# Reordering the top-MLP tail: layer 1 split around the last products, layer 2 looped by hidden half, finer layer 3 waits, later last band copy

A Trainium2 kernel in raw Bass, reviewed for correctness before it was run.

## The reference

~~~python
import numpy as np
import jax
import jax.numpy as jnp
def _softmax(x, axis=-1):
    return jax.nn.softmax(x, axis=axis)
def _gelu(x):
    return jax.nn.gelu(x, approximate=True)
def _silu(x):
    return jax.nn.silu(x)
def _sigmoid(x):
    return jax.nn.sigmoid(x)
def _layernorm(x, axis=-1, eps=1e-05):
    m = jnp.mean(x, axis=axis, keepdims=True)
    v = jnp.var(x, axis=axis, keepdims=True)
    return (x - m) / jnp.sqrt(v + eps)
def _scatter_add(tgt, idx, src, axis=0):
    return tgt.at[idx].add(src)
def _segment_sum(src, seg, n):
    return jax.ops.segment_sum(src, seg, n)
kernel_name = 'mk_dlrm_tower_d1_rec_r8_c0591b'
def setup_inputs(seed: int=0):
    np.random.seed(seed)
    _w = jnp.asarray
    def _rec_inputs():
        import jax
        import jax.numpy as jnp
        _tk = jax.random.key(seed)
        ids = jnp.stack([jax.random.randint(jax.random.fold_in(_tk, 200 + f), (512,), 0, v, jnp.int32) for f, v in enumerate([125000, 1000, 1000, 12500, 1000, 1000, 12500, 1250, 12500, 12500, 12500, 1000, 1250, 1000, 1000, 12500, 1000, 12500, 1250, 12500, 12500, 1250, 1000, 1000, 1000, 1000])], axis=1)
        tbl_0 = 0.05 * jax.random.normal(jax.random.fold_in(_tk, 500 + 0), (125000, 128), jnp.float32)
        tbl_1 = 0.05 * jax.random.normal(jax.random.fold_in(_tk, 500 + 1), (1000, 128), jnp.float32)
        tbl_2 = 0.05 * jax.random.normal(jax.random.fold_in(_tk, 500 + 2), (1000, 128), jnp.float32)
        tbl_3 = 0.05 * jax.random.normal(jax.random.fold_in(_tk, 500 + 3), (12500, 128), jnp.float32)
        tbl_4 = 0.05 * jax.random.normal(jax.random.fold_in(_tk, 500 + 4), (1000, 128), jnp.float32)
        tbl_5 = 0.05 * jax.random.normal(jax.random.fold_in(_tk, 500 + 5), (1000, 128), jnp.float32)
        tbl_6 = 0.05 * jax.random.normal(jax.random.fold_in(_tk, 500 + 6), (12500, 128), jnp.float32)
        tbl_7 = 0.05 * jax.random.normal(jax.random.fold_in(_tk, 500 + 7), (1250, 128), jnp.float32)
        tbl_8 = 0.05 * jax.random.normal(jax.random.fold_in(_tk, 500 + 8), (12500, 128), jnp.float32)
        tbl_9 = 0.05 * jax.random.normal(jax.random.fold_in(_tk, 500 + 9), (12500, 128), jnp.float32)
        tbl_10 = 0.05 * jax.random.normal(jax.random.fold_in(_tk, 500 + 10), (12500, 128), jnp.float32)
        tbl_11 = 0.05 * jax.random.normal(jax.random.fold_in(_tk, 500 + 11), (1000, 128), jnp.float32)
        tbl_12 = 0.05 * jax.random.normal(jax.random.fold_in(_tk, 500 + 12), (1250, 128), jnp.float32)
        tbl_13 = 0.05 * jax.random.normal(jax.random.fold_in(_tk, 500 + 13), (1000, 128), jnp.float32)
        tbl_14 = 0.05 * jax.random.normal(jax.random.fold_in(_tk, 500 + 14), (1000, 128), jnp.float32)
        tbl_15 = 0.05 * jax.random.normal(jax.random.fold_in(_tk, 500 + 15), (12500, 128), jnp.float32)
        tbl_16 = 0.05 * jax.random.normal(jax.random.fold_in(_tk, 500 + 16), (1000, 128), jnp.float32)
        tbl_17 = 0.05 * jax.random.normal(jax.random.fold_in(_tk, 500 + 17), (12500, 128), jnp.float32)
        tbl_18 = 0.05 * jax.random.normal(jax.random.fold_in(_tk, 500 + 18), (1250, 128), jnp.float32)
        tbl_19 = 0.05 * jax.random.normal(jax.random.fold_in(_tk, 500 + 19), (12500, 128), jnp.float32)
        tbl_20 = 0.05 * jax.random.normal(jax.random.fold_in(_tk, 500 + 20), (12500, 128), jnp.float32)
        tbl_21 = 0.05 * jax.random.normal(jax.random.fold_in(_tk, 500 + 21), (1250, 128), jnp.float32)
        tbl_22 = 0.05 * jax.random.normal(jax.random.fold_in(_tk, 500 + 22), (1000, 128), jnp.float32)
        tbl_23 = 0.05 * jax.random.normal(jax.random.fold_in(_tk, 500 + 23), (1000, 128), jnp.float32)
        tbl_24 = 0.05 * jax.random.normal(jax.random.fold_in(_tk, 500 + 24), (1000, 128), jnp.float32)
        tbl_25 = 0.05 * jax.random.normal(jax.random.fold_in(_tk, 500 + 25), (1000, 128), jnp.float32)
        _rk = jax.random.fold_in(_tk, 7)
        r_bottom_output = -0.000520686 + 1.00062 * jax.random.normal(jax.random.fold_in(_rk, 101), (512, 128), jnp.float32)
        W_top1 = 0.0456912 * jax.random.normal(jax.random.fold_in(_tk, 801), (479, 512), jnp.float32)
        W_top2 = 0.0441942 * jax.random.normal(jax.random.fold_in(_tk, 802), (512, 256), jnp.float32)
        W_top3 = 0.0625 * jax.random.normal(jax.random.fold_in(_tk, 803), (256, 1), jnp.float32)
        b_top1 = jnp.zeros((512,), jnp.float32)
        b_top2 = jnp.zeros((256,), jnp.float32)
        return (r_bottom_output, ids, tbl_0, tbl_1, tbl_2, tbl_3, tbl_4, tbl_5, tbl_6, tbl_7, tbl_8, tbl_9, tbl_10, tbl_11, tbl_12, tbl_13, tbl_14, tbl_15, tbl_16, tbl_17, tbl_18, tbl_19, tbl_20, tbl_21, tbl_22, tbl_23, tbl_24, tbl_25, W_top1, b_top1, W_top2, b_top2, W_top3)
    r_bottom_output, ids, tbl_0, tbl_1, tbl_2, tbl_3, tbl_4, tbl_5, tbl_6, tbl_7, tbl_8, tbl_9, tbl_10, tbl_11, tbl_12, tbl_13, tbl_14, tbl_15, tbl_16, tbl_17, tbl_18, tbl_19, tbl_20, tbl_21, tbl_22, tbl_23, tbl_24, tbl_25, W_top1, b_top1, W_top2, b_top2, W_top3 = _rec_inputs()
    def _L0_rec_setup():
        import jax, jax.numpy as jnp
        import numpy as np
        NUM_FEATURES = 27
        _TRIU_I, _TRIU_J = np.triu_indices(NUM_FEATURES, k=1)
        key = jax.random.key(seed)
        k1, k2 = jax.random.split(key)
        bottom_output = jax.random.normal(k1, (2048, 128), dtype=jnp.float32)
        embeddings = jax.random.normal(k2, (2048, 26, 128), dtype=jnp.float32)
        return {'bottom_output': bottom_output, 'embeddings': embeddings}
    _L0_rec_all = _L0_rec_setup()
    _L0_rec_in = {k: v for k, v in _L0_rec_all.items() if k in ()}
    del _L0_rec_all
    return {'r_bottom_output': r_bottom_output, 'ids': ids, 'tbl_0': tbl_0, 'tbl_1': tbl_1, 'tbl_2': tbl_2, 'tbl_3': tbl_3, 'tbl_4': tbl_4, 'tbl_5': tbl_5, 'tbl_6': tbl_6, 'tbl_7': tbl_7, 'tbl_8': tbl_8, 'tbl_9': tbl_9, 'tbl_10': tbl_10, 'tbl_11': tbl_11, 'tbl_12': tbl_12, 'tbl_13': tbl_13, 'tbl_14': tbl_14, 'tbl_15': tbl_15, 'tbl_16': tbl_16, 'tbl_17': tbl_17, 'tbl_18': tbl_18, 'tbl_19': tbl_19, 'tbl_20': tbl_20, 'tbl_21': tbl_21, 'tbl_22': tbl_22, 'tbl_23': tbl_23, 'tbl_24': tbl_24, 'tbl_25': tbl_25, 'W_top1': W_top1, 'b_top1': b_top1, 'W_top2': W_top2, 'b_top2': b_top2, 'W_top3': W_top3}
def reference(r_bottom_output, ids, tbl_0, tbl_1, tbl_2, tbl_3, tbl_4, tbl_5, tbl_6, tbl_7, tbl_8, tbl_9, tbl_10, tbl_11, tbl_12, tbl_13, tbl_14, tbl_15, tbl_16, tbl_17, tbl_18, tbl_19, tbl_20, tbl_21, tbl_22, tbl_23, tbl_24, tbl_25, W_top1, b_top1, W_top2, b_top2, W_top3):
    import jax
    import jax.numpy as jnp
    def _L0_rec_ref(bottom_output, embeddings):
        import jax, jax.numpy as jnp
        import numpy as np
        NUM_FEATURES = 27
        _TRIU_I, _TRIU_J = np.triu_indices(NUM_FEATURES, k=1)
        all_emb = jnp.concatenate([bottom_output[:, None, :], embeddings], axis=1)
        gram = jnp.einsum('bfd,bgd->bfg', all_emb, all_emb)
        return gram[:, _TRIU_I, _TRIU_J]
    e = jnp.stack([tbl_0[ids[:, 0]], tbl_1[ids[:, 1]], tbl_2[ids[:, 2]], tbl_3[ids[:, 3]], tbl_4[ids[:, 4]], tbl_5[ids[:, 5]], tbl_6[ids[:, 6]], tbl_7[ids[:, 7]], tbl_8[ids[:, 8]], tbl_9[ids[:, 9]], tbl_10[ids[:, 10]], tbl_11[ids[:, 11]], tbl_12[ids[:, 12]], tbl_13[ids[:, 13]], tbl_14[ids[:, 14]], tbl_15[ids[:, 15]], tbl_16[ids[:, 16]], tbl_17[ids[:, 17]], tbl_18[ids[:, 18]], tbl_19[ids[:, 19]], tbl_20[ids[:, 20]], tbl_21[ids[:, 21]], tbl_22[ids[:, 22]], tbl_23[ids[:, 23]], tbl_24[ids[:, 24]], tbl_25[ids[:, 25]]], axis=1)
    z = _L0_rec_ref(r_bottom_output, e)
    z = z.reshape(z.shape[0], -1)
    h = jnp.concatenate([z, r_bottom_output], axis=1)
    h = jnp.maximum(h @ W_top1 + b_top1, 0.0)
    h = jnp.maximum(h @ W_top2 + b_top2, 0.0)
    y = h @ W_top3
    return y
_drawn_inputs = setup_inputs
def setup_inputs(seed=0):
    import zlib
    import numpy as np
    out = dict(_drawn_inputs(seed))
    spreads = {'b_top1': (0.0, 0.1), 'b_top2': (0.0, 0.1)}
    factors = {}
    for name, (base, spread) in spreads.items():
        noise = np.random.default_rng([zlib.crc32(name.encode()), seed]).standard_normal(out[name].shape)
        drawn = base * np.exp(spread * noise) if base else spread * noise
        out[name] = jnp.asarray(drawn.astype(out[name].dtype))
    for name, factor in factors.items():
        out[name] = (out[name] * factor).astype(out[name].dtype)
    return out
~~~

## The kernel before

This version passed the check below.

~~~python
import concourse.bass as bass
from concourse import mybir
from contextlib import ExitStack
BATCH, DIM, TABLES = 512, 128, 26
FEATURES = TABLES + 1
SLOTS = 32
TILE = 128
TILES = BATCH // TILE
HID1, HID2 = 512, 256
TURN = 4
STRIPS = 4
STRIP_ITEMS = TILE // STRIPS
BANDS = (FEATURES - 1) // 2
FIRSTS_PER_CHUNK = 9
CHUNKS = FEATURES // FIRSTS_PER_CHUNK
CHUNK_ROWS = FIRSTS_PER_CHUNK * BANDS
BIAS_ROW = CHUNK_ROWS
PICKED = [1, 2, 4, 5, 11, 13, 14, 16, 22, 23, 24, 25]
PICKS = len(PICKED)
WHOLE = PICKS - 2
PARTS = [(i, 0, 2) for i in range(WHOLE)] + [(WHOLE, 0, 1), (WHOLE + 1, 0, 1), (WHOLE, 1, 2), (WHOLE + 1, 1, 2)]
SIDE = 256
COUPLES = PICKS // 2
GATHERED = [f for f in range(TABLES) if f not in PICKED]
ORDER = PICKED + GATHERED
PICK_ROWS = 1000
RPP = BIG_RPP = -(-PICK_ROWS // 128)
BIG_COUPLES = []
RAWS = 3
WARM_UP = 14
NARROW = (0, 1)
ACT_SHARE = {1: 2, 2: 2}
HALF = RPP // 2
FIRST_G = 1 + PICKS
TURNS = [list(range(i, min(i + TURN, FEATURES))) for i in range(FIRST_G, FEATURES, TURN)]
NT = len(TURNS)
def rpp(i):
    return BIG_RPP if i // 2 in BIG_COUPLES else RPP
def leads(i):
    return i in NARROW or i % 2 == 0
def places(i):
    half = rpp(i) // 2
    return list(range(half, rpp(i))) + list(range(1, half)) + [0]
def act_chunks(i):
    return places(i)[rpp(i) - ACT_SHARE.get(i, 1):]
def dve_chunks(i):
    return places(i)[:rpp(i) - ACT_SHARE.get(i, 1)]
def dve_onehots(i):
    return sum(len(dve_chunks(k)) for k in range(i) if leads(k))
def act_onehots(i):
    return sum(len(act_chunks(k)) for k in range(i) if leads(k))
def leader(i):
    return i if leads(i) else i - 1
AFTER_PICK = {2: [(0, 0)], 3: [(0, 1)], 4: [(0, 2)], 5: [(0, 3)], 6: [(1, 0)], 8: [(1, 1)], 9: [(1, 2)]}
TAIL_TURNS = [(1, 3), (2, 0), (2, 1), ("z", 0), (2, 2), (2, 3), ("z", 1), (3, 0), (3, 1), ("z", 2), (3, 2), (3, 3),
              ("z", 3)]
TURN_ORDER = [rows for i in range(PICKS) for rows in AFTER_PICK.get(i, [])] + TAIL_TURNS
PLACE = {what: n for n, what in enumerate(TURN_ORDER)}
BY_ACT = [n < len(TURN_ORDER) - len(TAIL_TURNS) for n in range(len(TURN_ORDER))]
COPIES = [BY_ACT[:n + 1].count(BY_ACT[n]) for n in range(len(TURN_ORDER))]
def dlrm_tower(nc, bottom_turned, ids, picked_ids, picked, tables, w1, w2, b2, w3, out):
    f32, f32r, i32 = mybir.dt.float32, mybir.dt.float32r, mybir.dt.int32
    ALU, ACT = mybir.AluOpType, mybir.ActivationFunctionType
    with ExitStack() as ctx:
        def sb(name, shape, dt=f32):
            return ctx.enter_context(nc.sbuf_tensor(name, shape, dt))
        def ps(name, shape):
            return ctx.enter_context(nc.psum_tensor(name, shape, f32))
        def sem(name):
            return ctx.enter_context(nc.semaphore(name))
        ids_all = sb("ids_all", [128, TILES, TABLES], i32)
        ids_wide = [sb(f"ids_wide{i}", [128, 2, BATCH], i32) for i in range(2)]
        row_int = sb("row_int", [128, RPP], i32)
        row_of = sb("row_of", [128, RPP])
        minus_row = sb("minus_row", [128, RPP])
        distance = sb("distance", [128, 2, BATCH])
        table_raw = [sb(f"table_raw{i}", [128, RPP, DIM]) for i in range(RAWS)]
        table_hi = [sb(f"table_hi{i}", [128, RPP, DIM], f32r) for i in range(2)]
        table_lo = [sb(f"table_lo{i}", [128, RPP, DIM], f32r) for i in range(2)]
        onehot = [sb(f"onehot{i}", [128, RPP, 2, BATCH], f32r) for i in range(2)]
        bottom_t = sb("bottom_t", [128, BATCH])
        rows = [sb(f"rows{i}", [128, FEATURES - FIRST_G, DIM]) for i in range(2)]
        features = sb("features", [128, BATCH // 2, FEATURES, 2])
        grams = sb("grams", [128, FEATURES - 1 + BANDS, SLOTS])
        bands = [sb(f"bands{i}", [128, CHUNKS, CHUNK_ROWS]) for i in range(2)]
        pairs = [sb(f"pairs{i}", [128, CHUNKS, TILE]) for i in range(2)]
        ident = sb("ident", [128, 128])
        w1_sb = sb("w1_sb", [128, CHUNKS + 1, HID1])
        w2_sb = sb("w2_sb", [128, HID1 // 128, HID2])
        b2_sb = sb("b2_sb", [128, HID2 // 128])
        w3_sb = sb("w3_sb", [128, HID2 // 128])
        h1 = sb("h1", [128, HID1 // 128, TILE])
        h2 = sb("h2", [128, HID2 // 128, TILE])
        y_sb = distance[0:1, 0, :]
        turn_ps = [ps(f"turn_ps{i}", [128, TURN, TILE]) for i in range(2)]
        prod_ps = [ps(f"prod_ps{i}", [128, STRIP_ITEMS, SLOTS]) for i in range(2)]
        mlp_ps = [ps(f"mlp_ps{i}", [128, 4, TILE]) for i in range(2)]
        pick_ps = mlp_ps
        def first_row(i):
            return 0
        def compared(i, c):
            if i in NARROW:
                return onehot[i // 2 % 2][:, c, i % 2, :]
            return onehot[i // 2 % 2][:, c, :, :]
        def onehot_of(i, c):
            return compared(i, c) if i in NARROW else compared(i, c)[:, i % 2, :]
        def ids_of(i):
            return ids_wide[i // 2 % 2][:, i % 2, :] if i in NARROW else ids_wide[i // 2 % 2][:]
        def distance_of(i):
            return distance[:, i % 2, :] if i in NARROW else distance[:]
        ids_in = sem("ids_in")
        first_wide_in = sem("first_wide_in")
        wide_in = [sem(f"wide_in{i}") for i in range(2)]
        first_half_in = sem("first_half_in")
        first_hi_ready = sem("first_hi_ready")
        first_lo_ready = sem("first_lo_ready")
        table_in = [sem(f"table_in{i}") for i in range(RAWS)]
        bottom_in = sem("bottom_in")
        w1_in = sem("w1_in")
        mlp_in = sem("mlp_in")
        rows_in = [[sem(f"rows_in{i}_{g}") for g in range(NT)] for i in range(2)]
        ident_zero = sem("ident_zero")
        ident_ready = sem("ident_ready")
        row_int_ready = sem("row_int_ready")
        row_of_ready = sem("row_of_ready")
        minus_row_ready = sem("minus_row_ready")
        distance_ready = sem("distance_ready")
        onehot_act = sem("onehot_act")
        hi_ready = sem("hi_ready")
        lo_ready = sem("lo_ready")
        onehot_ready = sem("onehot_ready")
        picked_done = sem("picked_done")
        picks_ready = sem("picks_ready")
        fills_ready = sem("fills_ready")
        warm_ready = sem("warm_ready")
        bottom_ready = sem("bottom_ready")
        turned = sem("turned")
        turn_dve = sem("turn_dve")
        turn_act = sem("turn_act")
        prods_done = sem("prods_done")
        grams_ready = sem("grams_ready")
        bands_ready = sem("bands_ready")
        h1_done = sem("h1_done")
        h1_ready = sem("h1_ready")
        h2_done = sem("h2_done")
        h2_ready = sem("h2_ready")
        y_done = sem("y_done")
        y_ready = sem("y_ready")
        out_done = sem("out_done")
        block = ctx.enter_context(nc.Block())
        @block.sync
        def _(sp):
            sp.dma_start(ids_all[:], ids).then_inc(ids_in, 16)
            sp.dma_start(table_raw[0][:, HALF:RPP, :], picked[0][:, HALF:RPP, :]).then_inc(first_half_in, 16)
            sp.dma_start(table_raw[0][:, 0:HALF, :], picked[0][:, 0:HALF, :]).then_inc(table_in[0], 16)
            sp.dma_start(ids_wide[0][:, 1, :], picked_ids[0][1].partition_broadcast(128)).then_inc(wide_in[0], 16)
            for i in range(1, PICKS):
                j = (i + 1) // 2
                if i % 2 == 1 and 2 <= j < COUPLES:
                    sp.wait_ge(onehot_ready, dve_onehots(2 * j - 2))
                    sp.wait_ge(distance_ready, act_onehots(2 * j - 2))
                    sp.dma_start(ids_wide[j % 2][:], picked_ids[j].partition_broadcast(128)).then_inc(wide_in[j % 2], 16)
                if i >= RAWS:
                    sp.wait_ge(lo_ready, i - RAWS + 1)
                    sp.wait_ge(hi_ready, i - RAWS + 1)
                sp.dma_start(table_raw[i % RAWS][:, 0:rpp(i), :], picked[i]).then_inc(table_in[i % RAWS], 16)
                if i == 1:
                    sp.dma_start(ids_wide[1][:], picked_ids[1].partition_broadcast(128)).then_inc(wide_in[1], 16)
                if i == 5:
                    sp.dma_start(bottom_t[:], bottom_turned).then_inc(bottom_in, 16)
            for c in range(CHUNKS + 1):
                sp.dma_start(w1_sb[:, c, :], w1[128 * c:128 * c + 128, :]).then_inc(w1_in, 16)
            sp.dma_start(w2_sb[:], w2.rearrange("(c p) n -> p c n", p=128)).then_inc(mlp_in, 16)
            sp.dma_start(b2_sb[:], b2).then_inc(mlp_in, 16)
            sp.dma_start(w3_sb[:], w3).then_inc(mlp_in, 16)
            sp.wait_ge(y_ready, TILES)
            sp.dma_start(out.rearrange("b n -> n b"), y_sb).then_inc(out_done, 16)
            sp.wait_ge(out_done, 16)
        @block.gpsimd
        def _(pool):
            nc.gpsimd.iota(row_int[:], pattern=[[1, RPP]], base=0, channel_multiplier=RPP).then_inc(row_int_ready, 1)
            nc.gpsimd.memset(ident[:], 0.0).then_inc(ident_zero, 1)
            pool.wait_ge(ident_zero, 1)
            nc.gpsimd.affine_select(out=ident[:], in_=ident[:], compare_op=ALU.not_equal, fill=1.0, base=0,
                                    pattern=[[-1, 128]], channel_multiplier=1).then_inc(ident_ready, 1)
            pool.wait_ge(ids_in, 16)
            for t in range(TILES):
                for g, turn in enumerate(TURNS):
                    if t >= 2:
                        pool.wait_ge(turned, PLACE[(t - 2, g)] + 1)
                    for slot in turn:
                        table = ORDER[slot - 1]
                        nc.gpsimd.indirect_dma_start(
                            out=rows[t % 2][:, slot - FIRST_G, :], out_offset=None, in_=tables[table],
                            in_offset=bass.IndirectOffsetOnAxis(ap=ids_all[:, t, table:table + 1], axis=0),
                        ).then_inc(rows_in[t % 2][g], 16)
        def copy_turned(engine_copy, n):
            what, part = TURN_ORDER[n]
            if what == "z":
                return engine_copy(pairs[part % 2][0:CHUNK_ROWS, :, :], turn_ps[n % 2][0:CHUNK_ROWS, 0:CHUNKS, :])
            slots = TURNS[part]
            dst = features[:, bass.ts(what, TILE // 2), slots[0]:slots[-1] + 1, :].rearrange("p b f i -> p f b i")
            return engine_copy(dst, turn_ps[n % 2][:, 0:len(slots), :].rearrange("p f (b i) -> p f b i", i=2))
        @block.vector
        def _(dve):
            def low_half(i, begin, end):
                return nc.vector.tensor_tensor(table_lo[i % 2][:, begin:end, :], table_raw[i % RAWS][:, begin:end, :],
                                               table_hi[i % 2][:, begin:end, :].bitcast(f32), ALU.subtract)
            def pick_operands(i):
                j = i // 2
                if i == 0:
                    dve.wait_ge(first_wide_in, 16)
                elif leads(i):
                    dve.wait_ge(wide_in[j % 2], 16 * (j // 2 + 1))
                if i % 2 == 0 and j >= 2:
                    dve.wait_ge(picked_done, 2 * (j - 1))
                if leads(i):
                    for c in dve_chunks(i):
                        nc.vector.tensor_scalar(compared(i, c), ids_of(i), row_of[:, first_row(i) + c:first_row(i) + c + 1],
                                                None, ALU.is_equal).then_inc(onehot_ready, 1)
                if i == 0:
                    dve.wait_ge(first_half_in, 16)
                    dve.wait_ge(first_hi_ready, 1)
                    low_half(0, HALF, RPP).then_inc(first_lo_ready, 1)
                dve.wait_ge(table_in[i % RAWS], 16 * (i // RAWS + 1))
                dve.wait_ge(hi_ready, i + 1)
                if i >= 2:
                    dve.wait_ge(picked_done, i - 1)
                low_half(i, 0, HALF if i == 0 else rpp(i)).then_inc(lo_ready, 1)
            def turn_out(n):
                dve.wait_ge(turned, n + 1)
                copy_turned(nc.vector.tensor_copy, n).then_inc(turn_dve, 1)
            def grams_out(t):
                dve.wait_ge(prods_done, t + 1)
                by_second = prod_ps[t % 2][:].rearrange("p m c -> p c m")
                if t >= 1:
                    dve.wait_ge(bands_ready, 2 * t)
                nc.vector.transpose(grams[:, 0:FEATURES - 1, :], by_second[:, 1:FEATURES, :]
                                    ).then_inc(grams_ready, 1)
                nc.vector.transpose(grams[:, FEATURES - 1:, :], by_second[:, 0:BANDS, :]
                                    ).then_inc(grams_ready, 1)
            nc.vector.memset(h1[:, 0, :], 0.0).then_inc(warm_ready, 1)
            dve.wait_ge(row_int_ready, 1)
            nc.vector.tensor_copy(row_of[:], row_int[:]).then_inc(row_of_ready, 1)
            for i in range(2):
                nc.vector.memset(pairs[i][96:128, :, :], 1.0).then_inc(fills_ready, 1)
                nc.vector.memset(prod_ps[i][:], 0.0).then_inc(fills_ready, 1)
            dve.wait_ge(row_of_ready, 1)
            for i in range(PICKS):
                pick_operands(i)
            dve.wait_ge(fills_ready, 4)
            turn_out(PLACE[(1, 3)])
            grams_out(0)
            turn_out(PLACE[(2, 0)])
            turn_out(PLACE[(2, 1)])
            turn_out(PLACE[("z", 0)])
            grams_out(1)
            turn_out(PLACE[(2, 2)])
            turn_out(PLACE[(2, 3)])
            turn_out(PLACE[("z", 1)])
            grams_out(2)
            turn_out(PLACE[(3, 0)])
            turn_out(PLACE[(3, 1)])
            turn_out(PLACE[("z", 2)])
            turn_out(PLACE[(3, 2)])
            turn_out(PLACE[(3, 3)])
            grams_out(3)
            turn_out(PLACE[("z", 3)])
        @block.scalar
        def _(act):
            def ids_distance(i, n):
                j = i // 2
                if n == 0:
                    if i == 0:
                        act.wait_ge(first_wide_in, 16)
                    else:
                        act.wait_ge(wide_in[j % 2], 16 * (j // 2 + 1))
                if i >= 2 or n >= 1:
                    act.wait_ge(onehot_act, act_onehots(i) + n)
                row = first_row(i) + act_chunks(i)[n]
                nc.scalar.activation(distance_of(i), ids_of(i), ACT.Abs, bias=minus_row[:, row:row + 1]
                                     ).then_inc(distance_ready, 1)
            def near_onehots(i, n):
                act.wait_ge(distance_ready, act_onehots(i) + n + 1)
                if n == 0 and i >= 4:
                    act.wait_ge(picked_done, 2 * (i // 2 - 1))
                nc.scalar.activation(compared(i, act_chunks(i)[n]), distance_of(i), ACT.Relu, bias=1.0, scale=-4.0
                                     ).then_inc(onehot_act, 1)
            def table_high(i):
                if i == 0:
                    act.wait_ge(first_half_in, 16)
                    nc.scalar.copy(table_hi[0][:, HALF:RPP, :], table_raw[0][:, HALF:RPP, :]
                                   ).then_inc(first_hi_ready, 1)
                act.wait_ge(table_in[i % RAWS], 16 * (i // RAWS + 1))
                if i >= 2:
                    act.wait_ge(picked_done, i - 1)
                end = HALF if i == 0 else rpp(i)
                nc.scalar.copy(table_hi[i % 2][:, 0:end, :], table_raw[i % RAWS][:, 0:end, :]).then_inc(hi_ready, 1)
            def operands(i):
                if leads(i):
                    ids_distance(i, 0)
                table_high(i)
                if leads(i):
                    near_onehots(i, 0)
                    for n in range(1, len(act_chunks(i))):
                        ids_distance(i, n)
                        near_onehots(i, n)
            def pick_out(part):
                i, begin, end = PARTS[part]
                act.wait_ge(picked_done, part + 1)
                nc.scalar.copy(features[:, SIDE // 2 * begin:SIDE // 2 * end, 1 + i, :],
                               pick_ps[i % 2][:, 2 * begin:2 * end, :].rearrange("p a (b i) -> p (a b) i", i=2)
                               ).then_inc(picks_ready, 1)
            def turn_out(n):
                act.wait_ge(turned, n + 1)
                copy_turned(nc.scalar.copy, n).then_inc(turn_act, 1)
            def bands_out(t):
                gram = grams[:]
                for half, (begin, end) in enumerate(((0, 1), (1, CHUNKS))):
                    act.wait_ge(grams_ready, 2 * t + half + 1)
                    band = bass.AP(gram.tensor, gram.offset + (SLOTS + 1) * FIRSTS_PER_CHUNK * begin,
                                   [gram.ap[0], [SLOTS + 1, FIRSTS_PER_CHUNK * (end - begin)], [SLOTS, BANDS]])
                    nc.scalar.copy(bands[t % 2][:, begin:end, :].rearrange("p q (f d) -> p (q f) d", d=BANDS), band
                                   ).then_inc(bands_ready, 1)
            def h1_out(t, bank):
                act.wait_ge(h1_done, 2 * t + (1 - bank) + 1)
                nc.scalar.activation(h1[:, 2 * bank:2 * bank + 2, :], mlp_ps[bank][:, 0:2, :], ACT.Relu
                                     ).then_inc(h1_ready, 1)
            def h2_out(t, bank):
                act.wait_ge(h2_done, 2 * t + (1 - bank) + 1)
                nc.scalar.activation(h2[:, bank, :], mlp_ps[bank][:, 2, :], ACT.Relu, bias=b2_sb[:, bank:bank + 1]
                                     ).then_inc(h2_ready, 1)
            def y_out(t):
                act.wait_ge(y_done, t + 1)
                nc.scalar.copy(y_sb[:, bass.ts(t, TILE)], mlp_ps[0][0:1, 3, :]).then_inc(y_ready, 1)
            act.dma_start(ids_wide[0][:, 0, :], picked_ids[0][0].partition_broadcast(128)).then_inc(first_wide_in, 16)
            act.wait_ge(row_int_ready, 1)
            nc.scalar.activation(minus_row[:], row_int[:], ACT.Copy, scale=-1.0).then_inc(minus_row_ready, 1)
            act.wait_ge(minus_row_ready, 1)
            for i in range(PICKS):
                operands(i)
                if i == 6:
                    act.wait_ge(bottom_in, 16)
                    nc.scalar.copy(features[:, :, 0, :], bottom_t[:].rearrange("p (b i) -> p b i", i=2)).then_inc(bottom_ready, 1)
                for rows_of in AFTER_PICK.get(i - 2, []):
                    turn_out(PLACE[rows_of])
                if 1 <= i:
                    pick_out(i - 1)
            pick_out(WHOLE + 1)
            pick_out(WHOLE + 2)
            act.wait_ge(fills_ready, 4)
            act.wait_ge(mlp_in, 48)
            act.wait_ge(onehot_act, act_onehots(PICKS))
            bands_out(0)
            pick_out(WHOLE + 3)
            bands_out(1)
            h1_out(0, 1)
            h1_out(0, 0)
            h2_out(0, 1)
            h2_out(0, 0)
            y_out(0)
            bands_out(2)
            h1_out(1, 1)
            h1_out(1, 0)
            h2_out(1, 1)
            h2_out(1, 0)
            y_out(1)
            bands_out(3)
            h1_out(2, 1)
            h1_out(2, 0)
            h2_out(2, 1)
            h2_out(2, 0)
            y_out(2)
            h1_out(3, 1)
            h1_out(3, 0)
            h2_out(3, 1)
            h2_out(3, 0)
            y_out(3)
        @block.tensor
        def _(pe):
            def acc(i, begin, end):
                return pick_ps[i % 2][:, 2 * begin:2 * end, :].rearrange("p a b -> p (a b)")
            def pick_high(part):
                i, begin, end = PARTS[part]
                if i == 0:
                    pe.wait_ge(first_hi_ready, 1)
                elif begin == 0:
                    pe.wait_ge(hi_ready, i + 1)
                if part >= 2:
                    pe.wait_ge(picks_ready, part - 1)
                for n, c in enumerate(places(i)):
                    if i == 0 and n == HALF:
                        pe.wait_ge(hi_ready, 1)
                    if begin == 0 and leads(i) and c in dve_chunks(i):
                        pe.wait_ge(onehot_ready, dve_onehots(i) + n + 1)
                    elif begin == 0 and leads(i):
                        pe.wait_ge(onehot_act, act_onehots(i) + act_chunks(i).index(c) + 1)
                    nc.tensor.matmul(acc(i, begin, end), table_hi[i % 2][:, c, :], onehot_of(i, c)[:, SIDE * begin:SIDE * end],
                                     start=(n == 0), stop=False, skip_group_check=True)
            def pick_low(part):
                i, begin, end = PARTS[part]
                if i == 0:
                    pe.wait_ge(first_lo_ready, 1)
                elif begin == 0:
                    pe.wait_ge(lo_ready, i + 1)
                for n, c in enumerate(places(i)):
                    if i == 0 and n == HALF:
                        pe.wait_ge(lo_ready, 1)
                    last = nc.tensor.matmul(acc(i, begin, end), table_lo[i % 2][:, c, :], onehot_of(i, c)[:, SIDE * begin:SIDE * end],
                                            start=False, stop=(n == RPP - 1), skip_group_check=True)
                last.then_inc(picked_done, 1)
            def copied(n):
                pe.wait_ge(turn_act if BY_ACT[n] else turn_dve, COPIES[n])
            def turn_bank_free(n):
                if n >= 2:
                    copied(n - 2)
            def turn(t, g):
                n = PLACE[(t, g)]
                pe.wait_ge(rows_in[t % 2][g], 16 * len(TURNS[g]) * (t // 2 + 1))
                turn_bank_free(n)
                for i, slot in enumerate(TURNS[g]):
                    last = nc.tensor.transpose(turn_ps[n % 2][:, i, :], rows[t % 2][:, slot - FIRST_G, :], ident[:])
                last.then_inc(turned, 1)
            def products(t, half):
                if half == 0:
                    for g in range(NT):
                        copied(PLACE[(t, g)])
                    if t >= 2:
                        pe.wait_ge(grams_ready, 2 * (t - 1))
                for m in range(STRIP_ITEMS // 2 * half, STRIP_ITEMS // 2 * (half + 1)):
                    for s in range(STRIPS):
                        b = TILE * t + STRIP_ITEMS * s + m
                        item = features[:, b // 2, :, b % 2]
                        last = nc.tensor.matmul(prod_ps[t % 2][32 * s:32 * s + FEATURES, m, 0:FEATURES],
                                                item, item, start=True, stop=True)
                if half == 1:
                    last.then_inc(prods_done, 1)
            def pairs_turn(t):
                n = PLACE[("z", t)]
                turn_bank_free(n)
                for q in range(CHUNKS):
                    if q < 2:
                        pe.wait_ge(bands_ready, 2 * t + q + 1)
                    last = nc.tensor.transpose(turn_ps[n % 2][0:CHUNK_ROWS, q, :], bands[t % 2][:, q, :], ident[:])
                last.then_inc(turned, 1)
            def layer1_units(t, n, c, start, stop):
                rhs = bottom_t[:, bass.ts(t, TILE)] if c == CHUNKS else pairs[t % 2][:, c, :]
                return nc.tensor.matmul(mlp_ps[n // 2][:, n % 2, :], w1_sb[:, c, 128 * n:128 * n + 128], rhs,
                                        start=start, stop=stop, skip_group_check=True)
            def layer1(t, bank):
                if bank == 1 and t >= 1:
                    pe.wait_ge(h2_ready, 2 * t - 1)
                elif t >= 1:
                    pe.wait_ge(y_ready, t)
                for n in (2 * bank, 2 * bank + 1):
                    layer1_units(t, n, CHUNKS, n % 2 == 0, False)
                if bank == 1 and t >= 1:
                    layer3(t - 1)
                if bank == 1:
                    copied(PLACE[("z", t)])
                for n in (2 * bank, 2 * bank + 1):
                    for c in range(CHUNKS):
                        last = layer1_units(t, n, c, False, c == CHUNKS - 1)
                last.then_inc(h1_done, 1)
            def layer2(t):
                for m in (1, 0):
                    for n, c in enumerate((2, 3, 0, 1)):
                        if m == 1 and n % 2 == 0:
                            pe.wait_ge(h1_ready, 2 * t + n // 2 + 1)
                        last = nc.tensor.matmul(mlp_ps[m][:, 2, :], w2_sb[:, c, 128 * m:128 * m + 128], h1[:, c, :],
                                                start=(n == 0), stop=(n == 3))
                    last.then_inc(h2_done, 1)
            def layer3(t):
                for n, m in enumerate((1, 0)):
                    pe.wait_ge(h2_ready, 2 * t + 2)
                    last = nc.tensor.matmul(mlp_ps[0][0:1, 3, :], w3_sb[:, m:m + 1], h2[:, m, :],
                                            start=(n == 0), stop=(n == 1))
                last.then_inc(y_done, 1)
            pe.wait_ge(warm_ready, 1)
            for _ in range(WARM_UP):
                nc.tensor.matmul(turn_ps[0][:, 0, :], h1[:, 0, :], h1[:, 0, :], start=True, stop=True)
            for i in range(WHOLE):
                pick_high(i)
                pick_low(i)
                for rows_of in AFTER_PICK.get(i, []):
                    if rows_of == (0, 0):
                        pe.wait_ge(ident_ready, 1)
                    turn(*rows_of)
            pick_high(WHOLE)
            pick_low(WHOLE)
            turn(1, 3)
            pick_high(WHOLE + 1)
            pick_low(WHOLE + 1)
            pick_high(WHOLE + 2)
            pe.wait_ge(fills_ready, 4)
            pe.wait_ge(bottom_ready, 1)
            pe.wait_ge(picks_ready, WHOLE + 2)
            products(0, 0)
            pick_low(WHOLE + 2)
            products(0, 1)
            turn(2, 0)
            pick_high(WHOLE + 3)
            products(1, 0)
            turn(2, 1)
            pick_low(WHOLE + 3)
            pairs_turn(0)
            products(1, 1)
            turn(2, 2)
            turn(2, 3)
            pe.wait_ge(w1_in, 16 * (CHUNKS + 1))
            pe.wait_ge(mlp_in, 48)
            pe.wait_ge(picks_ready, WHOLE + 4)
            layer1(0, 1)
            layer1(0, 0)
            products(2, 0)
            pairs_turn(1)
            layer2(0)
            products(2, 1)
            turn(3, 0)
            layer1(1, 1)
            layer1(1, 0)
            turn(3, 1)
            pairs_turn(2)
            layer2(1)
            layer1(2, 1)
            turn(3, 2)
            turn(3, 3)
            layer1(2, 0)
            products(3, 0)
            products(3, 1)
            layer2(2)
            pairs_turn(3)
            layer1(3, 1)
            layer1(3, 0)
            layer2(3)
            layer3(3)
_GATHERED = [f"tbl_{f}" for f in GATHERED]
def kernel(**inputs):
    import numpy as _np
    import concourse.bacc as _bacc
    from concourse import mybir as _mybir
    from concourse.bass_utils import run_bass_kernel_spmd as _run
    arrays = {n: _np.ascontiguousarray(inputs[n]) for n in ["W_top2"] + _GATHERED}
    arrays["bottom_turned"] = _np.ascontiguousarray(_np.asarray(inputs["r_bottom_output"]).T)
    for n in ("b_top2", "W_top3"):
        arrays[n] = _np.ascontiguousarray(_np.asarray(inputs[n]).reshape(HID2 // 128, 128).T)
    ids = _np.asarray(inputs["ids"])
    arrays["picked_ids"] = _np.ascontiguousarray(ids[:, PICKED].T).reshape(COUPLES, 2, BATCH)
    picked = _np.zeros((PICKS, 128 * RPP, DIM), _np.float32)
    for i, f in enumerate(PICKED):
        picked[i, :PICK_ROWS] = _np.asarray(inputs[f"tbl_{f}"])
    arrays["picked"] = picked.reshape(PICKS, 128, RPP, DIM)
    arrays["ids"] = _np.ascontiguousarray(ids.reshape(TILES, TILE, TABLES).transpose(1, 0, 2))
    w = _np.asarray(inputs["W_top1"])
    w1 = _np.zeros(((CHUNKS + 1) * 128, HID1), w.dtype)
    pair_row = _np.zeros((FEATURES, FEATURES), _np.int64)
    first, second = _np.triu_indices(FEATURES, k=1)
    pair_row[first, second] = pair_row[second, first] = _np.arange(len(first))
    feature = _np.array([0] + [1 + f for f in ORDER])
    one = _np.repeat(_np.arange(FEATURES), BANDS)
    other = (one + 1 + _np.tile(_np.arange(BANDS), FEATURES)) % FEATURES
    for q in range(CHUNKS):
        part = slice(CHUNK_ROWS * q, CHUNK_ROWS * (q + 1))
        w1[128 * q:128 * q + CHUNK_ROWS] = w[pair_row[feature[one[part]], feature[other[part]]]]
    w1[BIAS_ROW] = _np.asarray(inputs["b_top1"])
    w1[128 * CHUNKS:] = w[len(first):]
    arrays["W_top1"] = w1
    nc = _bacc.Bacc("TRN2", target_bir_lowering=False, num_devices=1)
    ap = {n: nc.dram_tensor(f"in_{n}_dram", a.shape, _mybir.dt.from_np(a.dtype), kind="ExternalInput").ap()
          for n, a in arrays.items()}
    out = nc.dram_tensor("out_0_dram", (BATCH, 1), _mybir.dt.float32, kind="ExternalOutput").ap()
    dlrm_tower(nc, ap["bottom_turned"], ap["ids"], ap["picked_ids"], ap["picked"],
               {f: ap[f"tbl_{f}"] for f in GATHERED}, ap["W_top1"], ap["W_top2"],
               ap["b_top2"], ap["W_top3"], out)
    r = _run(nc, [{f"in_{n}_dram": a for n, a in arrays.items()}], core_ids=[0])
    return r.results[0]["out_0_dram"]
~~~

## The change

The change shortens the stalls of TensorE in the last batch tiles. Layer 2 now consumes the two hidden chunks that are ready first for both of its output halves before it waits for the other two, and layer 3 starts on the first finished half of `h2`. Layer 1 of tile 2 is cut into a bottom part and two pair parts so that `products(3, 0)` can run between them. ScalarE evacuates layer 1 of tile 2 before it takes the last band copy.

~~~diff
--- before.py
+++ after.py
@@ -364,11 +364,11 @@
             h1_out(1, 0)
             h2_out(1, 1)
             h2_out(1, 0)
             y_out(1)
-            bands_out(3)
             h1_out(2, 1)
             h1_out(2, 0)
+            bands_out(3)
             h2_out(2, 1)
             h2_out(2, 0)
             y_out(2)
             h1_out(3, 1)
@@ -446,9 +446,9 @@
             def layer1_units(t, n, c, start, stop):
                 rhs = bottom_t[:, bass.ts(t, TILE)] if c == CHUNKS else pairs[t % 2][:, c, :]
                 return nc.tensor.matmul(mlp_ps[n // 2][:, n % 2, :], w1_sb[:, c, 128 * n:128 * n + 128], rhs,
                                         start=start, stop=stop, skip_group_check=True)
-            def layer1(t, bank):
+            def layer1_begin(t, bank):
                 if bank == 1 and t >= 1:
                     pe.wait_ge(h2_ready, 2 * t - 1)
                 elif t >= 1:
                     pe.wait_ge(y_ready, t)
@@ -457,23 +457,29 @@
                 if bank == 1 and t >= 1:
                     layer3(t - 1)
                 if bank == 1:
                     copied(PLACE[("z", t)])
-                for n in (2 * bank, 2 * bank + 1):
-                    for c in range(CHUNKS):
-                        last = layer1_units(t, n, c, False, c == CHUNKS - 1)
-                last.then_inc(h1_done, 1)
+            def layer1_pairs(t, n):
+                for c in range(CHUNKS):
+                    last = layer1_units(t, n, c, False, c == CHUNKS - 1)
+                if n % 2 == 1:
+                    last.then_inc(h1_done, 1)
+            def layer1(t, bank):
+                layer1_begin(t, bank)
+                layer1_pairs(t, 2 * bank)
+                layer1_pairs(t, 2 * bank + 1)
             def layer2(t):
-                for m in (1, 0):
-                    for n, c in enumerate((2, 3, 0, 1)):
-                        if m == 1 and n % 2 == 0:
-                            pe.wait_ge(h1_ready, 2 * t + n // 2 + 1)
-                        last = nc.tensor.matmul(mlp_ps[m][:, 2, :], w2_sb[:, c, 128 * m:128 * m + 128], h1[:, c, :],
-                                                start=(n == 0), stop=(n == 3))
-                    last.then_inc(h2_done, 1)
+                for half in range(2):
+                    pe.wait_ge(h1_ready, 2 * t + half + 1)
+                    for m in (1, 0):
+                        for c in (2 - 2 * half, 3 - 2 * half):
+                            last = nc.tensor.matmul(mlp_ps[m][:, 2, :], w2_sb[:, c, 128 * m:128 * m + 128], h1[:, c, :],
+                                                    start=(c == 2), stop=(c == 1), skip_group_check=True)
+                        if half == 1:
+                            last.then_inc(h2_done, 1)
             def layer3(t):
                 for n, m in enumerate((1, 0)):
-                    pe.wait_ge(h2_ready, 2 * t + 2)
+                    pe.wait_ge(h2_ready, 2 * t + n + 1)
                     last = nc.tensor.matmul(mlp_ps[0][0:1, 3, :], w3_sb[:, m:m + 1], h2[:, m, :],
                                             start=(n == 0), stop=(n == 1))
                 last.then_inc(y_done, 1)
             pe.wait_ge(warm_ready, 1)
@@ -524,10 +530,12 @@
             layer2(1)
             layer1(2, 1)
             turn(3, 2)
             turn(3, 3)
-            layer1(2, 0)
+            layer1_begin(2, 0)
+            layer1_pairs(2, 0)
             products(3, 0)
+            layer1_pairs(2, 1)
             products(3, 1)
             layer2(2)
             pairs_turn(3)
             layer1(3, 1)
~~~

## The check

The check is the build for the chip, then a run in the instruction-level simulator with its race detector on. The run must end, and the outputs must be finite and agree with the reference within bounds. The ways it can end:

A. it passes
B. a data race: two accesses to the same memory (SBUF, PSUM or DRAM) that nothing orders, a PSUM bank conflict among them
C. a semaphore race: a wait that different increments can meet, or an increment or clear that is not ordered with a wait and can change what the wait sees
D. deadlock or hang: instructions wait on each other for ever, whether the build finds the cycle, the simulator stops, or the run times out
E. NaN or inf turns up in an output or on the way
F. wrong values: finite, but they differ from the reference by more than the check allows
G. a read of memory that was never written or still holds another tile's data, or an access out of bounds
H. the build refuses the kernel: no space, an operand or instruction that the hardware rules do not allow, or a check of the builder such as low-precision accumulation
I. the chip stops the program with an error

## The review, before the run

**PSUM layout.** `mlp_ps[i]` is `[128, 4, TILE]` in fp32, 2 KiB per partition, so each is exactly one bank. Bank 0 holds layer 1 chunks 0 and 1, layer 2 half m=0 and the layer 3 row. Bank 1 holds chunks 2 and 3 and half m=1. The Trainium skill's PSUM page says two engines must not touch one bank and quadrant together, even at different columns, so waits must cover the bank.

**Layer 2 against `h1_out` (doubtful).** `h1_out(t, 1)` reads bank 1 and raises `h1_ready` to 2t+1. `h1_out(t, 0)` reads `mlp_ps[0][:, 0:2, :]` and raises it to 2t+2.
- Old code: m=1 ran all four chunks first and had waited for 2t+2 before m=0 touched bank 0.
- New code: at half=0 it waits only for `2 * t + half + 1` = 2t+1, then runs `for m in (1, 0)`. The m=0 matmuls for c=2 and c=3 write `mlp_ps[0][:, 2, :]`. Nothing orders these with the ScalarE read of columns 0:2 of that bank.
- Numbers for t=0: the wait is `h1_ready >= 1`, while the bank 0 reader finishes at 2.
- No earlier wait supplies the order. `pairs_turn(1)` before `layer2(0)` waits on `bands_out(1)`, which precedes `h1_out(0, *)` on ScalarE. `pairs_turn(2)` before `layer2(1)` waits on `bands_out(2)`, also before `h1_out(1, *)`. `layer2(2)` and `layer2(3)` have nothing better.

**Layer 3 against `h2_out` (doubtful).** The first wait falls from 2t+2 to `2 * t + n + 1` = 2t+1, so only `h2_out(t, 1)` has finished. The m=1 matmul then writes `mlp_ps[0][0:1, 3, :]` while `h2_out(t, 0)` may be reading `mlp_ps[0][:, 2, :]` on all partitions. Both touch quadrant 0 of bank 0. At t=3, `layer3(3)` directly follows the last layer 2 matmul, whose completion also releases `h2_out(3, 0)`, so real overlap is likely.

**Old discipline.** Elsewhere, bank reuse is guarded: `layer1_begin(t, 0)` waits `y_ready`, `layer1_begin(t, 1)` waits `h2_ready` 2t-1, picks wait `picks_ready`, and turns wait for the copy of n-2. The new waits cover the data read from `h1` and `h2`, but not the destination bank.

**Accumulation bits.** Safe. The two layer 2 groups now interleave, but in different banks; each starts at c=2 and stops at c=1. In layer 1 the even chunk clears the bank and the odd chunk overwrites. `products(3, 0)` between the pair parts writes other banks. A start clears bits and leaves data, so chunks 0 and 1 are not lost.

**Counts.** Safe. `layer1_pairs` increments `h1_done` only for odd n, giving two per tile, bank 1 first. `h2_done` rises only in half=1, m=1 first, matching `2 * t + (1 - bank) + 1`. The waits on `h1_ready` and `h2_ready` see one in-order producer.

**Deadlock.** None found. `bands_out(3)` needs `prods_done` 4 from `products(3, 1)`, which now follows `layer1_pairs(2, 1)`. That needs no later ScalarE work. `h1_out(2, *)` comes first on ScalarE, so `layer2(2)` is fed. `pairs_turn(3)` then waits for `bands_ready` 7 and 8.

**SBUF reuse.** Safe. `layer2(t)` precedes `layer1(t+1, 1)` on TensorE, so `h1` is not overwritten early. `layer3(t)` precedes `layer2(t+1)`, protecting `h2`. The later write of `bands[1]` still follows `pairs_turn(1)`.

**Shapes and numerics.** The chunk pairs are (2, 3) then (0, 1) for both m, the same summation order as before. No new uninitialised read appears.

**Least trusted place:** the m=0 matmuls of half=0 in `layer2`, then the first wait in `layer3`. If conflicts were judged only by bytes, both would pass, because the columns are disjoint.

Chances: A 9%, B 85%, C 1%, D 2%, E 0.5%, F 1%, G 0.5%, H 0.5%, I 0.5%.

Forecast: B

## The result

The version failed with a data race.

~~~text
PsumBankConflict: PSUM bank conflict (core 0): PE WRITE(mlp_ps0) and the earlier Activation READ(mlp_ps0) both use PSUM bank 6, partitions 0-31, and nothing orders them: the earlier instruction is Activation instruction #61 and engine PE is only synchronized with Activation instructions through #60. Two engines may not access one 2048-byte PSUM bank within the same 32-partition quadrant at the same time, reads included and whether or not their bytes overlap (here partitions 0-127 on Activation and 0-127 on PE): the bank is one single-ported RAM per partition and the hardware does not arbitrate. On trn2 the NEFF runs to completion and NRT reports TRAINIUM_NC_ERROR_TYPE_PSUM_COLLISION (NRT_EXEC_COMPLETED_WITH_ERR, code 1004), a colliding read can return corrupted data and a colliding Activation or DVE write is mostly dropped; measured for every pairing of a PE write, an Activation read or write and a DVE read or write in one block, clean across quadrants and across banks. Order the two with a semaphore wait, or put them on different banks. (neuron-cc's scheduler fences such pairs, in a pass concourse does not run; Tile serializes the accesses to each PSUM bank.)
Prior Instruction I-598 : ACT Activation wait:S[h1_done]>=2 out=[dt.float32@h1_set:[[512, 128], [1, 256]]] in=[dt.float32@mlp_ps0_set:[[512, 128], [1, 256]], 0, 1, 0] func=ActivationFunctionType.Relu  update:S[h1_ready]++1
Current Instruction I-1414 :  PE Matmult out=[dt.float32@mlp_ps0_set+256:[[512, 128], [1, 128]]] in=[dt.float32@h1_set+256:[[512, 128], [1, 128]], dt.float32@w2_sb_set+512:[[1024, 128], [1, 128]]] start_tensor_calc=True stop_tensor_calc=False tile_size=(128, 128) tile_position=(0, 0) 
~~~

## The repair

A later version passed the same check. Against the failing version:

~~~diff
--- before.py
+++ after.py
@@ -468,17 +468,16 @@
                 layer1_pairs(t, 2 * bank)
                 layer1_pairs(t, 2 * bank + 1)
             def layer2(t):
-                for half in range(2):
-                    pe.wait_ge(h1_ready, 2 * t + half + 1)
-                    for m in (1, 0):
-                        for c in (2 - 2 * half, 3 - 2 * half):
-                            last = nc.tensor.matmul(mlp_ps[m][:, 2, :], w2_sb[:, c, 128 * m:128 * m + 128], h1[:, c, :],
-                                                    start=(c == 2), stop=(c == 1), skip_group_check=True)
-                        if half == 1:
-                            last.then_inc(h2_done, 1)
+                for m in (1, 0):
+                    for n, c in enumerate((2, 3, 0, 1)):
+                        if m == 1 and n % 2 == 0:
+                            pe.wait_ge(h1_ready, 2 * t + n // 2 + 1)
+                        last = nc.tensor.matmul(mlp_ps[m][:, 2, :], w2_sb[:, c, 128 * m:128 * m + 128], h1[:, c, :],
+                                                start=(n == 0), stop=(n == 3))
+                    last.then_inc(h2_done, 1)
             def layer3(t):
                 for n, m in enumerate((1, 0)):
-                    pe.wait_ge(h2_ready, 2 * t + n + 1)
+                    pe.wait_ge(h2_ready, 2 * t + 2)
                     last = nc.tensor.matmul(mlp_ps[0][0:1, 3, :], w3_sb[:, m:m + 1], h2[:, m, :],
                                             start=(n == 0), stop=(n == 1))
                 last.then_inc(y_done, 1)
~~~

## Why

The fault is a missing order between TensorE and ScalarE on one PSUM bank. It comes from the new loop in `layer2`.

`mlp_ps[0]` is `[128, 4, TILE]` in fp32, which is 4 × 128 × 4 = 2048 bytes per partition, one whole bank. Columns 0:2 hold layer 1 chunks 0 and 1. Column 2 holds layer 2 half m=0, and column 3 the layer 3 row.

The two instructions can be identified from the message:
- The prior one waits `S[h1_done]>=2` and reads `mlp_ps0` for 256 elements into `h1`. `h1_out` waits `2 * t + (1 - bank) + 1`, so this is `h1_out(0, 0)`. Its completion raises `h1_ready` to 2.
- The current one writes `mlp_ps0_set+256`, which is column 2. It reads `h1_set+256`, so c=2, and `w2_sb_set+512` = 2 × 256 + 128 × 0, so m=0. It is the first m=0 matmul of half=0. It belongs to `layer2(0)`, because any later tile's wait would already cover `h1_out(0, 0)`.

The only wait of `layer2` in front of it is `pe.wait_ge(h1_ready, 2 * t + half + 1)`, which is 1. Value 1 means `h1_out(0, 1)` is done, and that instruction reads bank 1. `h1_out(0, 0)` is the next instruction on ScalarE. This fits "only synchronized with Activation instructions through #60" against "#61". The earlier `pairs_turn(1)` waits on `bands_out(1)`, which stands before both `h1_out` calls, so it adds nothing.

The wait was right for the data: c=2 and c=3 of `h1` are ready at 1. It does not cover the destination bank of m=0.

In the old loop m=1 ran first over all four chunks and waited for 2t+2 at n=2. Every m=0 matmul therefore came after `h1_out(t, 0)`. The repair restores that loop, so both `h1_out` reads of the tile finish before layer 2 writes `mlp_ps[0]`. This is a real ordering and cures the fault; it does not merely silence the check. The dropped `skip_group_check=True` and the rewritten `start` and `stop` conditions have no part in this, since each sum still starts at c=2 and stops at c=1.

The repair also puts `pe.wait_ge(h2_ready, 2 * t + 2)` back in `layer3`. With `2 * t + n + 1`, the m=1 matmul into `mlp_ps[0][0:1, 3, :]` waited only for `h2_out(t, 1)`. Meanwhile `h2_out(t, 0)` could be reading column 2 of the same bank, in quadrant 0 among others. By the code this is a second conflict of the same kind. No run shows it, because the check stopped at the first one, and no run shows a version with only one of the two reverts.

The split of `layer1` into `layer1_begin` and `layer1_pairs`, the move of `products(3, 0)`, and the later `bands_out(3)` remain in the version that passed, so they did not cause the failure.

## On a chip

Yes, it can do harm: the Trainium skill's PSUM page says a TensorE write and a ScalarE read in one bank and quadrant at the same time are not arbitrated, raise `PSUM_COLLISION` with status 1004 and can spoil the read, even at disjoint columns. Here the spoiled read would put wrong values into `h1`. Whether the two actually overlap in time on a chip is not shown by any run.

## The review in hindsight

The review was right, and it named the exact instruction pair. The deciding step was "Numbers for t=0: the wait is `h1_ready >= 1`, while the bank 0 reader finishes at 2", taken together with the layout that puts m=0 in the bank `h1_out(t, 0)` reads. It also closed the escape routes by placing `pairs_turn(1)` and its `bands_out(1)` before the reader.

There is one small gap, in the layer 3 paragraph. It says that at t=3 "real overlap is likely" because `layer3(3)` directly follows the last layer 2 matmul. TensorE still waits there for `h2_ready` to reach 7, that is, for `h2_out(3, 1)` to finish. That same completion lets ScalarE go on to `h2_out(3, 0)`, so the missing order stands and the overlap is plausible, but the review left this step out and no run shows the overlap.

## What to carry to other kernels

When a wait is lowered so that an engine starts on partial input, check what the old, higher wait also protected, above all the PSUM bank being written. A loop interchange can move a write to a second bank ahead of the wait that used to stand before it. Guard PSUM by bank and 32-partition quadrant: disjoint columns in one bank and quadrant still conflict between two engines. For each lowered threshold, list the other engines' readers and writers of the destination bank and the semaphore value at which each one finishes.
